# A change to a kernel

A Trainium2 kernel in raw Bass. Each change is traced through the code before it is run; then its result is given, and at the end why.

## The inputs

From the reference program:

~~~python
kernel_name = 'mk_xattn_seq_d4_seqx_r8_58afd3'
~~~

The reference program's inputs, by name, type and shape:

~~~text
x: float32 [16, 256, 128]
ctx_1024: float32 [16, 1601, 128]
mask_BxS2_ff1: float32 [16, 1601]
L0_xattn_sa_wq: float32 [128, 128]
L0_xattn_sa_bq: float32 [128]
L0_xattn_sa_wk: float32 [128, 128]
L0_xattn_sa_bk: float32 [128]
L0_xattn_sa_wv: float32 [128, 128]
L0_xattn_sa_bv: float32 [128]
L0_xattn_sa_wo: float32 [128, 128]
L0_xattn_sa_bo: float32 [128]
L0_xattn_ca_wq: float32 [128, 128]
L0_xattn_ca_bq: float32 [128]
L0_xattn_ca_wk: float32 [128, 128]
L0_xattn_ca_bk: float32 [128]
L0_xattn_ca_wv: float32 [128, 128]
L0_xattn_ca_bv: float32 [128]
L0_xattn_ca_wo: float32 [128, 128]
L0_xattn_ca_bo: float32 [128]
L0_xattn_ff_w1: float32 [128, 512]
L0_xattn_ff_b1: float32 [512]
L0_xattn_ff_w2: float32 [512, 128]
L0_xattn_ff_b2: float32 [128]
L0_xattn_ln1_g: float32 [128]
L0_xattn_ln1_b: float32 [128]
L0_xattn_ln2_g: float32 [128]
L0_xattn_ln2_b: float32 [128]
L0_xattn_ln3_g: float32 [128]
L0_xattn_ln3_b: float32 [128]
L1_xattn_W_qkv: float32 [128, 384]
L1_xattn_W_self_out: float32 [128, 128]
L1_xattn_W_q: float32 [128, 128]
L1_xattn_W_kv: float32 [128, 256]
L1_xattn_W_cross_out: float32 [128, 128]
L1_xattn_W1: float32 [128, 512]
L1_xattn_b1: float32 [512]
L1_xattn_W2: float32 [512, 128]
L1_xattn_b2: float32 [128]
L1_xattn_ln1_scale: float32 [128]
L1_xattn_ln1_bias: float32 [128]
L1_xattn_ln2_scale: float32 [128]
L1_xattn_ln2_bias: float32 [128]
L1_xattn_ln3_scale: float32 [128]
L1_xattn_ln3_bias: float32 [128]
L2_xattn_wq: float32 [128, 128]
L2_xattn_wk: float32 [128, 128]
L2_xattn_wv: float32 [128, 128]
L2_xattn_wo: float32 [128, 128]
L2_xattn_bo: float32 [128]
L2_xattn_ln_gamma: float32 [128]
L2_xattn_ln_beta: float32 [128]
L3_xattn_gamma: float32 [128]
L3_xattn_beta: float32 [128]
~~~

## The kernel

This version passes the check below. Parts that the changes do not touch are left out, as marked.

~~~python
from contextlib import ExitStack
import concourse.bass as bass
from concourse import mybir
F32 = mybir.dt.float32
BF16 = mybir.dt.bfloat16
ALU = mybir.AluOpType
ACT = mybir.ActivationFunctionType
AX_X = mybir.AxisListType.X
B, SQ, SK, D = 16, 256, 1601, 128
H, DK = 16, 8
FF = 512
QT = SQ // 128
NPAIR = H // 2
SCALE = float(DK) ** -0.5
NEG = -1.0e9
VW = DK + 1
QW = 32
SELF, CROSS = 0, 1
KIND = [SELF, CROSS, SELF, CROSS, CROSS]
NP_ = len(KIND)
CAUSAL, MASKED = 2, 4
HAS_FF = {1, 3}
K_PART = [0, 0, 0, 1, 1, 2]
Q_PART = [0, 1, 2, 0, 1, 0]
HEAD_ROWS = 8 * len(K_PART)
MASK_ROW = 2 * HEAD_ROWS
MAX_ROW = 128 - 3
KEYS = {SELF: SQ, CROSS: SK}
GROUPS = {SELF: [[0, 1]], CROSS: [[0, 1, 2, 3], [4, 5, 6, 7], [8, 9, 10, 11], [12]]}
KCHUNK = {SELF: [(0, 256)], CROSS: [(0, 400), (400, 400), (800, 400), (1200, 401)]}
VCHUNK = GROUPS
MAX_LAG = 6
UNIT_LAG = 2
PRING = 4
def tile_rows(kind, t):
    return min(128, KEYS[kind] - 128 * t)
def units(p):
    return [(h, g) for h in range(H) for g in range(len(GROUPS[KIND[p]]))]
def post_tasks(p):
    t = {2: ["sel3"], 3: ["tsu0", "tsu1"], 4: ["tat"], 5: ["op"]}
    if p == 0:
        t[6] = ["lnA"]
        t[9] = ["outR", "tT"]
    elif p == 1:
        t[6] = ["lnA"]
        t[8] = ["tX", "f0", "f1"]
        t[10] = ["ff"]
        t[11] = ["lnB"]
        t[13] = ["outR", "lnC"]
        t[15] = ["tT"]
    elif p == 2:
        t[6] = ["outR", "lnC"]
        t[9] = ["tT"]
    elif p == 3:
        t[6] = ["lnA"]
        t[8] = ["tX", "f0", "f1"]
        t[10] = ["ff"]
        t[12] = ["outR", "tT"]
    else:
        t[3].append("phik")
        t[6] = ["lnA"]
        t[7] = ["kv"]
        t[8] = ["tX", "phiq"]
        t[10] = ["la"]
        t[11] = ["lnC"]
        t[13] = ["outR"]
    return t
def prep_tasks(p):
    if KIND[p] == SELF:
        return {0: ["q", "k0"], 1: ["v0", "qsplit", "ksplit", "spread"]}
    return {0: ["q", "k0", "k1"], 1: ["qsplit", "k2", "k3"], 2: ["ksplit", "spread", "v0"], 3: ["v1"], 4: ["v2", "v3"]}
def schedule(m, n, o):
    out = []
    prep = prep_tasks(n) if n is not None else {}
    post = post_tasks(o) if o is not None else {}
    lag = [("o", u) for u in range(len(units(o)))][-UNIT_LAG:] if o is not None else []
    for s in range(H):
        if s == 0:
            out.append(("load_res", None))
        others = [(x, "n") for x in prep.get(s, [])] + [(x, "o") for x in post.get(s, [])]
        who, h = ("m", H - MAX_LAG + s) if s < MAX_LAG else ("n", s - MAX_LAG)
        mp = m if who == "m" else n
        maxima = []
        if mp is not None:
            if h % 4 == 0 and h > 0:
                maxima.append(("mt", who, h // 4 - 1))
            if KIND[mp] == CROSS:
                maxima += [("mx", who, h, i, c) for i in range(QT) for c in range(4)]
                if h % 4 == 3:
                    maxima.append(("nm", who, h // 4))
            else:
                maxima.append(("mx", who, h, 0, 0))
        if s == MAX_LAG and m is not None:
            maxima.insert(0, ("mt", "m", H // 4 - 1))
        mine = [("m", s * len(GROUPS[KIND[m]]) + g) for g in range(len(GROUPS[KIND[m]]))] if m is not None else []
        steps = max(1, len(mine))
        side = maxima[:]
        for g in range(steps):
            if mine:
                out.append(("st",) + mine[g])
                lag.append(mine[g])
            k = -(-len(side) // (steps - g))
            half = (k + 1) // 2
            out += side[:half]
            if lag and (mine and len(lag) > UNIT_LAG or not mine):
                out.append(("pv",) + lag.pop(0))
            out += side[half:k]
            side = side[k:]
            r = -(-len(others) // (steps - g))
            out += [(x[0], x[1]) for x in others[:r]]
            others = others[r:]
        if m is not None and s in (6, 10, 14):
            out.append(("sel%d" % ((s - 6) // 4), "m"))
        if s == 7:
            out.append(("load_next", None))
    return out
def is_work(t):
    name = t[0]
    return name in ("q", "mx", "mt", "tat", "op", "tX", "tT", "ff", "f0", "f1", "kv", "la") or \
        name[:3] in ("sel", "tsu") or name[:2] in ("k0", "k1", "k2", "k3", "v0", "v1", "v2", "v3")
def kinds(i):
    f = lambda j: j // B if 0 <= j < NP_ * B else None
    return f(i), f(i + 1), f(i - 1)
def ln_labels(x):
    return [f"{x}.{y}" for y in ("s0", "s1", "a0", "a1", "n0", "n1")]
def dve_order(p):
    out = []
    for s in sorted(post_tasks(p)):
        for t in post_tasks(p)[s]:
            if t == "sel3":
                out += ["sel3"]
            elif t in ("tsu0", "tsu1"):
                out += ["rec" + t[3], "att" + t[3]]
            elif t == "op":
                out += ["res"]
            elif t[:2] == "ln":
                out += ln_labels(t)
            elif t in ("ff", "phik", "phiq"):
                out += [t]
            elif t == "la":
                out += ["lad", "lar", "la0", "la1"]
    return out
# ... lines 143 to 155 left out
def act_order(p):
    out = []
    for s in sorted(post_tasks(p)):
        for t in post_tasks(p)[s]:
            if t in ("tat", "tX", "tT", "kv"):
                out += [t]
            elif t in ("f0", "f1"):
                out += [t + "a", t + "b"]
            elif t in ("phik", "phiq"):
                out += [t + ".exp"]
    return out
class Job:
    def __init__(self, p, b, par):
        self.p, self.b, self.par = p, b, par
class JobSem:
    def __init__(self, sem, count):
        self.sem, self.count = sem, count
        self.base = [sum(B * c for c in count[:p]) for p in range(len(count))]
    def wait(self, eng, job, k):
        if isinstance(job.b, int):
            v = self.base[job.p] + self.count[job.p] * job.b + k
            assert v > 0
        else:
            v = job.b * self.count[job.p] + (self.base[job.p] + k)
        eng.wait_ge(self.sem, v)
class WaitsApart:
    def __init__(self, eng, tick):
        self.eng, self.tick = eng, tick
    def wait_ge(self, sem, value):
        self.eng.wait_ge(sem, value)
        self.eng.sem_inc(self.tick, 1)
class Ring:
    def __init__(self, ready, free):
        self.ready, self.free = ready, free
        self.start = {}
        at = [0, 0]
        for i in range(-1, NP_ * B + 1):
            self.start[i] = tuple(at)
            n = sum(is_work(t) for t in schedule(*kinds(i)))
            at = [at[0] + (n + 1) // 2, at[1] + n // 2]
    def value(self, it, w, k):
        if isinstance(it.i, int):
            return self.start[it.i][w] + k
        first = it.p * B + 2
        per = self.start[first + 1][w] - self.start[first][w]
        return it.b * per + (self.start[first][w] - 2 * per + k)
    def fill(self, eng, it, n):
        w, k = n % 2, n // 2
        if not (isinstance(it.i, int) and self.start[it.i][w] + k == 0):
            eng.wait_ge(self.free[w], self.value(it, w, k))
    def take(self, eng, it, n):
        eng.wait_ge(self.ready[n % 2], self.value(it, n % 2, n // 2 + 1))
class Iteration:
    def __init__(self, i, p=None, b=None, par=None):
        self.i, self.p, self.b = i, p, b
        if i is not None:
            m, n, o = kinds(i)
            self.m = Job(m, i % B, i % 2) if m is not None else None
            self.n = Job(n, (i + 1) % B, (i + 1) % 2) if n is not None else None
            self.o = Job(o, (i - 1) % B, (i - 1) % 2) if o is not None else None
            self.after = i + 2 < NP_ * B and Job((i + 2) // B, (i + 2) % B, i % 2) or None
        else:
            m = n = o = p
            self.m, self.n, self.o = Job(p, b, par), Job(p, b + 1, 1 - par), Job(p, b - 1, 1 - par)
            self.after = None
        self.tasks = schedule(m, n, o)
    def job(self, c):
        return {"m": self.m, "n": self.n, "o": self.o}[c]
def iterations(eng, run):
    run(Iteration(-1))
    for p in range(NP_):
        run(Iteration(p * B))
        run(Iteration(p * B + 1))
        with eng.Fori(0, (B - 4) // 2) as turn:
            run(Iteration(None, p, 2 * turn + 2, 0))
            run(Iteration(None, p, 2 * turn + 3, 1))
        for i in range(B - 2, B):
            run(Iteration(p * B + i))
    run(Iteration(NP_ * B))
def build(nc, t, out):
    with ExitStack() as ctx:
        def sb(name, shape, dt=F32):
            return ctx.enter_context(nc.sbuf_tensor(name, shape, dt))
        def sem(name):
            return ctx.enter_context(nc.semaphore(name))
        score_bank = [ctx.enter_context(nc.psum_tensor(f"score_bank{i}", [128, 4 * SQ], F32)) for i in range(2)]
        out_bank = [ctx.enter_context(nc.psum_tensor(f"out_bank{i}", [128, 512], F32)) for i in range(2)]
        work = [ctx.enter_context(nc.psum_tensor(f"work{i}", [128, 512], F32)) for i in range(2)]
        res_d = [t["x"]] + [nc.dram_tensor(f"res{p}", [B, SQ, D], F32).ap() for p in range(1, NP_)]
        src_d = [t["xT"]] + [nc.dram_tensor(f"src{p}", [B, D, SQ], F32).ap() for p in range(1, NP_)]
        amask_d = nc.dram_tensor("amask", [B, 3, SK], BF16).ap()
        kp_d = [nc.dram_tensor(f"k_parts{i}", [3, D, SK], BF16).ap() for i in range(2)]
        qp_d = [nc.dram_tensor(f"q_parts{i}", [3, D, SQ], BF16).ap() for i in range(2)]
        weights = []
        def weight(name, src, n):
            w = sb(name, [128, n])
            weights.append((w[:], src))
            return w
# ... lines 254 to 282 left out
        def row(name, src):
            r = sb(name, [128, D])
            weights.append((r[:], src.partition_broadcast(128)))
            return r
# ... lines 287 to 314 left out
        vx = [sb(f"vx{i}", [128, 13, H, VW]) for i in range(2)]
        part_max = sb("part_max", [128, 2, QT, 4, 4])
        neg_max = sb("neg_max", [128, 2, QT, 4])
        nmt = sb("nmt", [4, 2, SQ])
        nmt_rest = sb("nmt_rest", [4, 2, SQ])
        nmt_part = sb("nmt_part", [4, 2, 3, SQ], BF16)
        probs = sb("probs", [128, PRING, 4 * SQ])
        head_out = sb("head_out", [128, 8, SQ])
        quad_out = sb("quad_out", [128, 4, SQ])
        recip = sb("recip", [128, QT, H])
        att = sb("att", [128, QT, D])
        att_t = sb("att_t", [128, SQ])
        res = sb("res", [128, QT, D])
# ... lines 328 to 339 left out
        phiq = sb("phiq", [128, SQ])
        la_rec = sb("la_rec", [128, 2, QT])
        def per_kind(a, c):
            return [c if KIND[p] == CROSS else a for p in range(NP_)]
        nk = per_kind(1, 4)
        nu = [len(units(p)) for p in range(NP_)]
        loaded = sem("loaded")
        setup_pool, setup_dve, setup_act = sem("setup_pool"), sem("setup_dve"), sem("setup_act")
        setup_dma = sem("setup_dma")
        src_loaded = JobSem(sem("src_loaded"), [16] * NP_)
        ctx_loaded = JobSem(sem("ctx_loaded"), per_kind(0, 16))
        mask_loaded = JobSem(sem("mask_loaded"), [0, 0, 0, 0, 16])
        ctxn_loaded = JobSem(sem("ctxn_loaded"), [0, 0, 0, 0, 32])
# ... lines 353 to 361 left out
        q_stored = JobSem(sem("q_stored"), [16] * NP_)
        k_stored = JobSem(sem("k_stored"), [16] * NP_)
        max_ready = JobSem(sem("max_ready"), per_kind(0, 4))
        max_turned = JobSem(sem("max_turned"), [8] * NP_)
        max_split = JobSem(sem("max_split"), [12] * NP_)
        max_sent = [JobSem(sem(f"max_sent{i}"), [16 * 6] * NP_) for i in range(2)]
        scores_ready = JobSem(sem("scores_ready"), nu)
        probs_ready = JobSem(sem("probs_ready"), nu)
        probs_used = JobSem(sem("probs_used"), nu)
        head_copied = JobSem(sem("head_copied"), [H] * NP_)
        heads_added = JobSem(sem("heads_added"), [4] * NP_)
        quad_copied = JobSem(sem("quad_copied"), [3] * NP_)
        post_v = JobSem(sem("post_v"), [len(dve_order(p)) for p in range(NP_)])
        post_g = JobSem(sem("post_g"), [len(pool_order(p)) for p in range(NP_)])
        post_a = JobSem(sem("post_a"), [len(act_order(p)) for p in range(NP_)])
        src_stored = JobSem(sem("src_stored"), [16] * 4 + [0])
        res_stored = JobSem(sem("res_stored"), [16] * NP_)
        ring = Ring([sem("work_ready0"), sem("work_ready1")], [sem("work_free0"), sem("work_free1")])
        def V(eng, job, label):
            post_v.wait(eng, job, dve_order(job.p).index(label) + 1)
        def G(eng, job, label):
            post_g.wait(eng, job, pool_order(job.p).index(label) + 1)
        def A(eng, job, label):
            post_a.wait(eng, job, act_order(job.p).index(label) + 1)
        weights.append((key_mask[0:B, :], t["mask"]))
        n_weights = len(weights)
        tick = sem("tick")
        def apart(eng):
            eng.sem_inc(tick, 1)
        def parts_by_head(stored, part, a, width):
            return stored[part].rearrange("(p s d) n -> s d p n", s=2, d=DK)[a][:, :, 0:width]
        def x_of(p, where):
            return {"lnA": (xa, ya), "lnB": (xa, ya), "lnC": ((ya if p == 1 else xa), zc)}[where]
# ... lines 395 to 409 left out
        def final(p):
            return {0: (ya, ya), 1: (ya, zc), 2: (xa, zc), 3: (xa, xa), 4: (zc, None)}[p]
        def prev_any(job):
            if isinstance(job.b, int):
                j = job.p * B + job.b - 1
                return Job(j // B, j % B, j % 2) if j >= 0 else None
            return Job(job.p, job.b - 1, 1 - job.par)
        def val(s, job, k):
            return job.b * s.count[job.p] + (s.base[job.p] + k)
        def prev_job(it, c):
            if c == "m":
                return it.o
            j = it.o
            if isinstance(j.b, int):
                return Job((j.p * B + j.b - 1) // B, (j.b - 1) % B, 1 - j.par) if j.p * B + j.b > 0 else None
            return Job(j.p, j.b - 1, 1 - j.par)
        block = ctx.enter_context(nc.Block())
        @block.sync
        def _(sp):
# ... lines 429 to 449 left out
            def run(it):
                for task in it.tasks:
                    name = task[0]
                    if name == "load_res":
                        if it.o is not None:
                            o = it.o
                            if not (isinstance(o.b, int) and o.b == 0 and o.p == 0):
                                V(waits, prev_any(o), "res")
                            if o.p > 0:
                                res_stored.wait(waits, Job(o.p - 1, o.b, 0), 16)
                            sp.dma_start(res[:], res_d[o.p][o.b].rearrange("(i q) d -> q i d", q=128))\
                                .then_inc(res_loaded.sem, 16)
                            if o.p == 4:
                                if not (isinstance(o.b, int) and o.b == 0):
                                    A(waits, prev_any(o), "kv")
                                full = SK // 128
                                sp.dma_start(ctx_n[:, 0:full, 0:D], t["ctx"][o.b][0:full * 128, :]
# ... lines 467 to 473 left out
                        else:
                            load_job(Job(it.p, it.b + 2, it.m.par), False)
                    elif name == "spread":
                        n = it.n
                        width = KEYS[KIND[n.p]]
                        if it.o is not None:
                            scores_ready.wait(waits, it.o, len(units(it.o.p)))
                        q_split.wait(waits, n, 3)
                        q_ready.wait(waits, n, 2)
                        sp.dma_start(qp_d[n.par].rearrange("c r n -> r c n"), q_part[:]).then_inc(q_stored.sem, 16)
                        k_split.wait(waits, n, k_split.count[n.p])
                        k_ready.wait(waits, n, k_ready.count[n.p])
                        sp.dma_start(kp_d[n.par][:, :, 0:width].rearrange("c r n -> r c n"), k_part[:, :, 0:width])\
                            .then_inc(k_stored.sem, 16)
                        q_stored.wait(waits, n, 16)
                        for r, part in enumerate(Q_PART):
                            for a in range(2):
                                sp.dma_start(qx[n.par][HEAD_ROWS * a + 8 * r:HEAD_ROWS * a + 8 * r + 8, a::2, :],
                                             parts_by_head(qp_d[n.par], part, a, SQ)).then_inc(q_spread.sem, 16)
                        k_stored.wait(waits, n, 16)
                        for r, part in enumerate(K_PART):
                            for a in range(2):
                                sp.dma_start(kx[n.par][HEAD_ROWS * a + 8 * r:HEAD_ROWS * a + 8 * r + 8, :, 0:width],
                                             parts_by_head(kp_d[n.par], part, a, width)).then_inc(k_spread.sem, 16)
                        if n.p == MASKED:
                            sp.dma_start(kx[n.par][MASK_ROW:MASK_ROW + 3, :, :],
                                         amask_d[n.b].unsqueeze(1).to_broadcast([3, NPAIR, SK])).then_inc(k_spread.sem, 16)
                    elif name == "mt":
                        job, quad = it.job(task[1]), task[2]
                        max_split.wait(waits, job, 3 * quad + 3)
                        max_turned.wait(waits, job, 2 * quad + 2)
                        for c in range(3):
                            sp.dma_start(qx[job.par][MAX_ROW + c:MAX_ROW + c + 1, 4 * quad:4 * quad + 4, :],
                                         nmt_part[0:4, quad % 2, c, :]).then_inc(max_sent[quad % 2].sem, 16)
                    elif name == "outR":
                        o = it.o
                        tile, _ = final(o.p)
                        final_ready(waits, o)
                        dst = out if o.p == 4 else res_d[o.p + 1]
                        sp.dma_start(dst[o.b].rearrange("(i q) d -> q i d", q=128), tile[:])\
                            .then_inc(res_stored.sem, 16)
                    elif name == "tT":
                        A(waits, it.o, "tT")
                        sp.dma_start(src_d[it.o.p + 1][it.o.b], yt[:]).then_inc(src_stored.sem, 16)
            def final_ready(eng, o):
                if o.p == 0:
                    G(eng, o, "lnA.b")
                elif o.p == 1:
                    G(eng, o, "lnB.b")
                elif o.p == 2:
                    V(eng, o, "res")
                elif o.p == 3:
                    G(eng, o, "b2")
                else:
                    G(eng, o, "lnC.b")
            iterations(sp, run)
            res_stored.wait(waits, Job(4, B - 1, 1), 16)
            src_stored.wait(waits, Job(3, B - 1, 1), 16)
        @block.tensor
        def _(pe):
# ... lines 534 to 536 left out
            def run(it):
                n_work = 0
                for task in it.tasks:
                    name = task[0]
                    bank = None
                    if is_work(task):
                        ring.fill(pe, it, n_work)
                        w = n_work % 2
                        bank = work[w]
                        n_work += 1
                    if name == "st":
                        job, u = it.m, task[2]
                        h, g = units(job.p)[u]
                        kind = KIND[job.p]
                        if g == 0 and h % 4 == 0:
                            max_sent[(h // 4) % 2].wait(pe, job, 48 * (h // 8) + 48)
                        if u >= 2:
                            probs_ready.wait(pe, job, u - 1)
                        elif it.o is not None:
                            probs_ready.wait(pe, it.o, len(units(it.o.p)) + u - 1)
                        dst = score_bank[u % 2]
                        ks = kx[job.par]
                        for j, tl in enumerate(GROUPS[kind][g]):
                            rows = tile_rows(kind, tl)
                            o_ = dst[0:rows, j * SQ:(j + 1) * SQ]
                            last = nc.tensor.matmul(o_, ks[:, h // 2, 128 * tl:128 * tl + rows], qx[job.par][:, h, :],
                                                    start=True, stop=job.p != CAUSAL)
                            if job.p == CAUSAL:
                                last = nc.tensor.matmul(o_, ident_bf[:], causal_k[:, tl, :], start=False, stop=True)
                        last.then_inc(scores_ready.sem, 1)
                    elif name == "pv":
                        job, u = it.job(task[1]), task[2]
# ... lines 569 to 572 left out
                            v_ready.wait(pe, job, v_ready.count[job.p])
                        if g == 0:
                            if h >= 2:
                                head_copied.wait(pe, job, h - 1)
                            elif prev is not None:
                                head_copied.wait(pe, prev, H - 1 + h)
                        probs_ready.wait(pe, job, u + 1)
                        tiles = GROUPS[kind]
                        n_tiles = sum(len(x) for x in tiles)
                        for j, tl in enumerate(tiles[g]):
                            rows = tile_rows(kind, tl)
                            quad = tl % 4
                            last = nc.tensor.matmul(out_bank[h % 2][32 * quad:32 * quad + VW, 0:SQ],
                                                    vx[job.par][0:rows, tl, h, :], probs[0:rows, u % PRING, j * SQ:(j + 1) * SQ],
                                                    start=tl < 4, stop=tl + 4 >= n_tiles, tile_position=(0, 32 * quad))
                        last.then_inc(probs_used.sem, 1)
                    elif name == "q":
                        n = it.n
                        src_loaded.wait(pe, n, 16)
                        nc.tensor.matmul(bank[:, 0:SQ], wq[n.p][:], src_t[:], start=True, stop=True).then_inc(ring.ready[w], 1)
                    elif name[0] == "k" and name[1:].isdigit():
                        n, c = it.n, int(name[1])
# ... lines 595 to 598 left out
                        s = ctx_t if kind == CROSS else src_t
                        nc.tensor.matmul(bank[:, 0:k], wk[n.p][:], s[:, a:a + k], start=True, stop=True).then_inc(ring.ready[w], 1)
                    elif name[0] == "v":
                        n, c = it.n, int(name[1])
                        kind = KIND[n.p]
                        s = ctx_t if kind == CROSS else src_t
                        for j, tl in enumerate(VCHUNK[kind][c]):
                            rows = tile_rows(kind, tl)
                            last = nc.tensor.matmul(bank[0:rows, j * D:(j + 1) * D], s[:, 128 * tl:128 * tl + rows], wv[n.p][:],
                                                    start=True, stop=True)
                        last.then_inc(ring.ready[w], 1)
                        if c == len(VCHUNK[kind]) - 1:
                            pe.wait_ge(ring.ready[w], ring.value(it, w, (n_work - 1) // 2 + 1))
                            pe.sem_inc(qkv_done.sem, 1)
                    elif name == "mx":
                        job, h, i, c = it.job(task[1]), task[2], task[3], task[4]
                        kind = KIND[job.p]
                        if h == 0 and i == 0 and c == 0:
                            q_spread.wait(pe, job, 192)
# ... lines 618 to 623 left out
                        else:
                            for i in range(QT):
# ... lines 626 to 628 left out
                                if job.p == CAUSAL:
                                    last = nc.tensor.matmul(o_, ident_bf[:], causal_q[:, i, :], start=False, stop=True)
                        last.then_inc(ring.ready[w], 1)
                    elif name == "mt":
                        job, quad = it.job(task[1]), task[2]
                        if KIND[job.p] == CROSS:
                            max_ready.wait(pe, job, quad + 1)
                        else:
                            for x in range(2):
                                pe.wait_ge(ring.free[x], ring.value(it, x, (n_work - x) // 2))
                        for i in range(QT):
                            last = nc.tensor.transpose(bank[0:4, 128 * i:128 * i + 128], neg_max[:, quad % 2, i, :], ident[:])
                        last.then_inc(ring.ready[w], 1)
                    elif name[:3] == "sel":
                        job, quad = it.job(task[1]), int(name[3])
                        head_copied.wait(pe, job, 4 * quad + 4)
                        apart(pe)
                        q = 32 * min(4, KEYS[KIND[job.p]] // 128)
                        for j in range(4):
                            last = nc.tensor.matmul(bank[32 * j:32 * j + 32, 0:SQ], quad_sum[0:q, :], head_out[0:q, (4 * quad + j) % 8, :],
                                                    start=True, stop=True, tile_position=(0, 32 * j))
                        last.then_inc(ring.ready[w], 1)
                    elif name[:3] == "tsu":
                        i = int(name[3])
                        V(pe, it.o, "sel3")
                        for q in range(4):
                            last = nc.tensor.transpose(bank[:, 128 * q:128 * q + 128], quad_out[:, q, 128 * i:128 * i + 128], ident[:])
                        last.then_inc(ring.ready[w], 1)
                    elif name == "tat":
                        for i in range(QT):
                            V(pe, it.o, f"att{i}")
                            last = nc.tensor.transpose(bank[:, 128 * i:128 * i + 128], att[:, i, :], ident[:])
                        last.then_inc(ring.ready[w], 1)
                    elif name == "op":
                        A(pe, it.o, "tat")
                        for i in range(QT):
                            last = nc.tensor.matmul(bank[:, D * i:D * i + D], att_t[:, 128 * i:128 * i + 128], wo[it.o.p][:],
                                                    start=True, stop=True)
                        last.then_inc(ring.ready[w], 1)
                    elif name in ("tX", "tT"):
                        p = it.o.p
# ... lines 670 to 678 left out
                    elif name in ("f0", "f1"):
                        A(pe, it.o, "tX")
                        for j in range(2):
                            c = 2 * int(name[1]) + j
                            last = nc.tensor.matmul(bank[:, SQ * j:SQ * j + SQ], ff1[it.o.p][:, 128 * c:128 * c + 128], yt[:],
                                                    start=True, stop=True)
                        last.then_inc(ring.ready[w], 1)
                    elif name == "ff":
                        A(pe, it.o, "f1b")
                        for i in range(QT):
                            for c in range(FF // 128):
                                last = nc.tensor.matmul(bank[:, D * i:D * i + D], hid[:, c, 128 * i:128 * i + 128], ff2[it.o.p][:, c, :],
                                                        start=c == 0, stop=c == FF // 128 - 1)
                        last.then_inc(ring.ready[w], 1)
                    elif name == "kv":
                        V(pe, it.o, "phik")
                        for tl in range(13):
                            rows = tile_rows(CROSS, tl)
                            last = nc.tensor.matmul(bank[:, 0:D + 1], phi[0:rows, tl, :], ctx_n[0:rows, tl, :], start=tl == 0, stop=tl == 12)
                        last.then_inc(ring.ready[w], 1)
                    elif name == "la":
                        V(pe, it.o, "phiq")
                        A(pe, it.o, "kv")
                        for i in range(QT):
                            last = nc.tensor.matmul(bank[:, 256 * i:256 * i + D + 1], phiq[:, 128 * i:128 * i + 128], kv_sb[:],
                                                    start=True, stop=True)
                        last.then_inc(ring.ready[w], 1)
            iterations(pe, run)
        @block.scalar
        def _(act):
# ... lines 709 to 712 left out
            act.wait_ge(setup_dma, 16)
            def run(it):
                n_work = 0
                for task in it.tasks:
                    name = task[0]
                    if is_work(task):
                        k_w, w = n_work, n_work % 2
                        bank = work[w]
                        n_work += 1
                    if name == "st":
                        job, u = it.m, task[2]
                        h, g = units(job.p)[u]
                        kind = KIND[job.p]
                        prev = it.o
                        scores_ready.wait(act, job, u + 1)
                        if u >= PRING:
                            probs_used.wait(act, job, u - PRING + 1)
                        elif prev is not None:
                            probs_used.wait(act, prev, len(units(prev.p)) + u - PRING + 1)
                        tiles = GROUPS[kind][g]
                        rows, cols = tile_rows(kind, tiles[-1]), SQ * len(tiles)
                        nc.scalar.activation(probs[0:rows, u % PRING, 0:cols], score_bank[u % 2][0:rows, 0:cols], ACT.Exp)\
                            .then_inc(probs_ready.sem, 1)
                    elif name == "pv":
                        job, u = it.job(task[1]), task[2]
                        h, g = units(job.p)[u]
                        n_tiles = sum(len(x) for x in GROUPS[KIND[job.p]])
                        if g == len(GROUPS[KIND[job.p]]) - 1:
                            probs_used.wait(act, job, u + 1)
                            if h % 4:
                                pass
# ... lines 744 to 749 left out
                    elif name == "q":
                        n = it.n
                        ring.take(act, it, k_w)
                        if n.p * B > 0 or not isinstance(n.b, int) or n.b > 0:
                            prev = prev_any(n)
                            q_split.wait(act, prev, 3)
                            q_spread.wait(act, prev, 192)
                        bias = colv[f"bq{n.p}"][:, 0:1] if n.p < 2 else 0.0
                        f = ACT.Identity if n.p < 2 else ACT.Copy
# ... lines 759 to 762 left out
                    elif name[0] == "k" and name[1:].isdigit():
                        n, c = it.n, int(name[1])
                        ring.take(act, it, k_w)
                        if c == 0 and (n.p * B > 0 or not isinstance(n.b, int) or n.b > 0):
                            prev = prev_any(n)
                            k_split.wait(act, prev, k_split.count[prev.p])
                            k_spread.wait(act, prev, k_spread.count[prev.p])
                        bias = colv[f"bk{n.p}"][:, 0:1] if n.p < 2 else 0.0
# ... lines 771 to 830 left out
        def _(dve):
# ... lines 832 to 857 left out
            def layer_norm(o, name):
# ... lines 859 to 868 left out
                if name == "lnA" or name == "lnC":
                    prev = prev_any(o)
                    if prev is not None:
                        res_stored.wait(dve, prev, 16)
                if name == "lnB":
                    V(dve, o, "ff")
                for i in range(QT):
                    nc.vector.tensor_scalar(y[:, i, :], x[:, i, :], mean_var[:, s, i, 0:1], rstd[:, s, i:i + 1],
                                            ALU.subtract, ALU.mult).then_inc(post_v.sem, 1)
            def run(it):
                n_work = 0
                for task in it.tasks:
                    name = task[0]
                    if is_work(task):
                        k_w, w = n_work, n_work % 2
                        bank = work[w]
                        n_work += 1
                    if name == "mx":
                        job, h, i, c = it.job(task[1]), task[2], task[3], task[4]
                        ring.take(dve, it, k_w)
                        quad, q2 = h // 4, (h // 4) % 2
# ... lines 890 to 893 left out
                        if KIND[job.p] == CROSS:
                            k = KCHUNK[CROSS][c][1]
                            nc.vector.tensor_reduce(part_max[:, q2, i, h % 4, c:c + 1], bank[:, 0:k], AX_X, ALU.max)\
                                .then_inc(ring.free[w], 1)
                        else:
                            nc.vector.tensor_reduce(neg_max[:, q2, :, h % 4:h % 4 + 1], bank[:].rearrange("p (i k) -> p i k", i=QT),
                                                    AX_X, ALU.max, negate=True).then_inc(ring.free[w], 1)
                    elif name == "nm":
                        job, quad = it.job(task[1]), task[2]
                        dve.wait_ge(ring.free[0], ring.value(it, 0, (n_work + 1) // 2))
                        dve.wait_ge(ring.free[1], ring.value(it, 1, n_work // 2))
                        nc.vector.tensor_reduce(neg_max[:, quad % 2, :, :], part_max[:, quad % 2, :, :, :], AX_X, ALU.max,
                                                negate=True).then_inc(max_ready.sem, 1)
                    elif name[0] == "v":
                        n, c = it.n, int(name[1])
                        kind = KIND[n.p]
                        ring.take(dve, it, k_w)
                        if c == 0 and it.o is not None:
                            j = it.o
                            probs_used.wait(dve, j, len(units(j.p)))
                        tiles = VCHUNK[kind][c]
                        rows = tile_rows(kind, tiles[-1])
# ... lines 916 to 1020 left out
            def step(ins):
                ins.then_inc(setup_pool, 1)
                done[0] += 1
                pool.wait_ge(setup_pool, done[0])
# ... lines 1025 to 1044 left out
            def both(v):
                return v[:].unsqueeze(1).to_broadcast([128, QT, D])
# ... lines 1047 to 1088 left out
N_SETUP_POOL = 16
N_SETUP_DVE = 19
_OUTS = [((16, 256, 128), 'float32')]
def kernel(**inputs):
# ... lines 1093 to 1103 left out
    for name, a in given.items():
        arrays[f"in_{name}_dram"] = a
        aps[name] = nc.dram_tensor(f"in_{name}_dram", a.shape, _mybir.dt.from_np(a.dtype), kind="ExternalInput").ap()
    shape, dtype = _OUTS[0]
    out = nc.dram_tensor("out_0_dram", shape, _mybir.dt.from_np(_np.dtype(dtype)), kind="ExternalOutput").ap()
# ... lines 1109 to 1112 left out
~~~

## The check

Each version is built for the chip and then run in the instruction-level simulator with its race detector on. The run must end, and the outputs must be finite and agree with the reference within bounds. A version can fail by a data race, a semaphore race, a deadlock, NaN or inf, wrong values, a read of memory that it has not written, or a refusal by the build. The simulator fills memory that was never written with NaN and refuses most reads of bytes that still belong to an earlier tile. The race detector takes semaphore waits and drains, with what follows from them, as order. Queue order serves between TensorE's matmuls and transposes, except in the row-tile case below; on another engine it does not order a compute instruction's write after an earlier compute instruction's read, whatever the distance. It also counts as data races, when nothing orders them, two engines on one PSUM bank and 32-partition quadrant, reads included; two matmuls from different row tiles of one tiling mode into one bank and quadrant; and two Pool instructions in which different Q7 cores both read or both write the same 16 partitions, the cores being counted from each operand's start partition. A wait on an engine's compute instruction covers its earlier compute instructions. Most reads of SBUF or PSUM bytes last written under another tensor's name are refused, padding included.

## Change 1, to the kernel above

~~~diff
--- before.py
+++ after.py
@@ -1,4 +1,5 @@
 from contextlib import ExitStack
+from functools import lru_cache
 import concourse.bass as bass
 from concourse import mybir
 F32 = mybir.dt.float32
@@ -26,16 +27,30 @@
 MASK_ROW = 2 * HEAD_ROWS
 MAX_ROW = 128 - 3
 KEYS = {SELF: SQ, CROSS: SK}
+STEPS = {SELF: [[0, 1]], CROSS: [[2 * s, 2 * s + 1] for s in range(6)] + [[12]]}
 GROUPS = {SELF: [[0, 1]], CROSS: [[0, 1, 2, 3], [4, 5, 6, 7], [8, 9, 10, 11], [12]]}
 KCHUNK = {SELF: [(0, 256)], CROSS: [(0, 400), (400, 400), (800, 400), (1200, 401)]}
 VCHUNK = GROUPS
 MAX_LAG = 6
-UNIT_LAG = 2
-PRING = 4
+PV_LAG = 3
+SBANKS = 3
+PRING = 8
+BANKS = 3
 def tile_rows(kind, t):
     return min(128, KEYS[kind] - 128 * t)
+@lru_cache(None)
 def units(p):
     return [(h, g) for h in range(H) for g in range(len(GROUPS[KIND[p]]))]
+@lru_cache(None)
+def steps(p):
+    return [(h, s) for h in range(H) for s in range(len(STEPS[KIND[p]]))]
+@lru_cache(None)
+def unit_of(p, v):
+    h, s = steps(p)[v]
+    return units(p).index((h, STEPS[KIND[p]][s][0] // 4))
+@lru_cache(None)
+def last_step(p, u):
+    return max(v for v in range(len(steps(p))) if unit_of(p, v) == u)
 def post_tasks(p):
     t = {2: ["sel3"], 3: ["tsu0", "tsu1"], 4: ["tat"], 5: ["op"]}
     if p == 0:
@@ -67,13 +82,20 @@
     return t
 def prep_tasks(p):
     if KIND[p] == SELF:
-        return {0: ["q", "k0"], 1: ["v0", "qsplit", "ksplit", "spread"]}
+        return {0: ["q", "k0"], 1: ["qsplit", "ksplit", "spread"], 3: ["v0"]}
     return {0: ["q", "k0", "k1"], 1: ["qsplit", "k2", "k3"], 2: ["ksplit", "spread", "v0"], 3: ["v1"], 4: ["v2", "v3"]}
+@lru_cache(None)
 def schedule(m, n, o):
     out = []
     prep = prep_tasks(n) if n is not None else {}
     post = post_tasks(o) if o is not None else {}
-    lag = [("o", u) for u in range(len(units(o)))][-UNIT_LAG:] if o is not None else []
+    lag = []
+    if o is not None:
+        lag = [("o", u, last_step(o, u) - len(steps(o)) + PV_LAG) for u in range(len(units(o)))]
+        lag = [x for x in lag if x[2] >= 0]
+    if m is not None:
+        lag += [("m", u, last_step(m, u) + PV_LAG) for u in range(len(units(m)))]
+        lag = [x for x in lag if x[2] < len(steps(m))]
     for s in range(H):
         if s == 0:
             out.append(("load_res", None))
@@ -92,21 +114,26 @@
                 maxima.append(("mx", who, h, 0, 0))
         if s == MAX_LAG and m is not None:
             maxima.insert(0, ("mt", "m", H // 4 - 1))
-        mine = [("m", s * len(GROUPS[KIND[m]]) + g) for g in range(len(GROUPS[KIND[m]]))] if m is not None else []
-        steps = max(1, len(mine))
+        mine = []
+        if m is not None:
+            per = len(STEPS[KIND[m]])
+            mine = list(range(s * per, s * per + per))
+        turns = max(1, len(mine))
         side = maxima[:]
-        for g in range(steps):
+        for g in range(turns):
             if mine:
-                out.append(("st",) + mine[g])
-                lag.append(mine[g])
-            k = -(-len(side) // (steps - g))
+                out.append(("st", "m", mine[g]))
+            k = -(-len(side) // (turns - g))
             half = (k + 1) // 2
             out += side[:half]
-            if lag and (mine and len(lag) > UNIT_LAG or not mine):
-                out.append(("pv",) + lag.pop(0))
+            if mine:
+                while lag and lag[0][2] <= mine[g]:
+                    out.append(("pv",) + lag.pop(0)[:2])
+            elif lag:
+                out.append(("pv",) + lag.pop(0)[:2])
             out += side[half:k]
             side = side[k:]
-            r = -(-len(others) // (steps - g))
+            r = -(-len(others) // (turns - g))
             out += [(x[0], x[1]) for x in others[:r]]
             others = others[r:]
         if m is not None and s in (6, 10, 14):
@@ -188,11 +215,14 @@
     def __init__(self, ready, free):
         self.ready, self.free = ready, free
         self.start = {}
-        at = [0, 0]
+        at = [0] * BANKS
         for i in range(-1, NP_ * B + 1):
             self.start[i] = tuple(at)
             n = sum(is_work(t) for t in schedule(*kinds(i)))
-            at = [at[0] + (n + 1) // 2, at[1] + n // 2]
+            at = [a + self.fills(w, n) for w, a in enumerate(at)]
+    @staticmethod
+    def fills(w, n):
+        return (n - w + BANKS - 1) // BANKS
     def value(self, it, w, k):
         if isinstance(it.i, int):
             return self.start[it.i][w] + k
@@ -200,11 +230,11 @@
         per = self.start[first + 1][w] - self.start[first][w]
         return it.b * per + (self.start[first][w] - 2 * per + k)
     def fill(self, eng, it, n):
-        w, k = n % 2, n // 2
+        w, k = n % BANKS, n // BANKS
         if not (isinstance(it.i, int) and self.start[it.i][w] + k == 0):
             eng.wait_ge(self.free[w], self.value(it, w, k))
     def take(self, eng, it, n):
-        eng.wait_ge(self.ready[n % 2], self.value(it, n % 2, n // 2 + 1))
+        eng.wait_ge(self.ready[n % BANKS], self.value(it, n % BANKS, n // BANKS + 1))
 class Iteration:
     def __init__(self, i, p=None, b=None, par=None):
         self.i, self.p, self.b = i, p, b
@@ -238,9 +268,9 @@
             return ctx.enter_context(nc.sbuf_tensor(name, shape, dt))
         def sem(name):
             return ctx.enter_context(nc.semaphore(name))
-        score_bank = [ctx.enter_context(nc.psum_tensor(f"score_bank{i}", [128, 4 * SQ], F32)) for i in range(2)]
+        score_bank = [ctx.enter_context(nc.psum_tensor(f"score_bank{i}", [128, 2 * SQ], F32)) for i in range(SBANKS)]
         out_bank = [ctx.enter_context(nc.psum_tensor(f"out_bank{i}", [128, 512], F32)) for i in range(2)]
-        work = [ctx.enter_context(nc.psum_tensor(f"work{i}", [128, 512], F32)) for i in range(2)]
+        work = [ctx.enter_context(nc.psum_tensor(f"work{i}", [128, 512], F32)) for i in range(BANKS)]
         res_d = [t["x"]] + [nc.dram_tensor(f"res{p}", [B, SQ, D], F32).ap() for p in range(1, NP_)]
         src_d = [t["xT"]] + [nc.dram_tensor(f"src{p}", [B, D, SQ], F32).ap() for p in range(1, NP_)]
         amask_d = nc.dram_tensor("amask", [B, 3, SK], BF16).ap()
@@ -318,7 +348,7 @@
         nmt = sb("nmt", [4, 2, SQ])
         nmt_rest = sb("nmt_rest", [4, 2, SQ])
         nmt_part = sb("nmt_part", [4, 2, 3, SQ], BF16)
-        probs = sb("probs", [128, PRING, 4 * SQ])
+        probs = sb("probs", [128, PRING, 2 * SQ])
         head_out = sb("head_out", [128, 8, SQ])
         quad_out = sb("quad_out", [128, 4, SQ])
         recip = sb("recip", [128, QT, H])
@@ -343,6 +373,7 @@
             return [c if KIND[p] == CROSS else a for p in range(NP_)]
         nk = per_kind(1, 4)
         nu = [len(units(p)) for p in range(NP_)]
+        ns = [len(steps(p)) for p in range(NP_)]
         loaded = sem("loaded")
         setup_pool, setup_dve, setup_act = sem("setup_pool"), sem("setup_dve"), sem("setup_act")
         setup_dma = sem("setup_dma")
@@ -365,8 +396,8 @@
         max_turned = JobSem(sem("max_turned"), [8] * NP_)
         max_split = JobSem(sem("max_split"), [12] * NP_)
         max_sent = [JobSem(sem(f"max_sent{i}"), [16 * 6] * NP_) for i in range(2)]
-        scores_ready = JobSem(sem("scores_ready"), nu)
-        probs_ready = JobSem(sem("probs_ready"), nu)
+        scores_ready = JobSem(sem("scores_ready"), ns)
+        probs_ready = JobSem(sem("probs_ready"), ns)
         probs_used = JobSem(sem("probs_used"), nu)
         head_copied = JobSem(sem("head_copied"), [H] * NP_)
         heads_added = JobSem(sem("heads_added"), [4] * NP_)
@@ -376,7 +407,7 @@
         post_a = JobSem(sem("post_a"), [len(act_order(p)) for p in range(NP_)])
         src_stored = JobSem(sem("src_stored"), [16] * 4 + [0])
         res_stored = JobSem(sem("res_stored"), [16] * NP_)
-        ring = Ring([sem("work_ready0"), sem("work_ready1")], [sem("work_free0"), sem("work_free1")])
+        ring = Ring([sem(f"work_ready{w}") for w in range(BANKS)], [sem(f"work_free{w}") for w in range(BANKS)])
         def V(eng, job, label):
             post_v.wait(eng, job, dve_order(job.p).index(label) + 1)
         def G(eng, job, label):
@@ -477,7 +508,7 @@
                         n = it.n
                         width = KEYS[KIND[n.p]]
                         if it.o is not None:
-                            scores_ready.wait(waits, it.o, len(units(it.o.p)))
+                            scores_ready.wait(waits, it.o, ns[it.o.p])
                         q_split.wait(waits, n, 3)
                         q_ready.wait(waits, n, 2)
                         sp.dma_start(qp_d[n.par].rearrange("c r n -> r c n"), q_part[:]).then_inc(q_stored.sem, 16)
@@ -541,22 +572,22 @@
                     bank = None
                     if is_work(task):
                         ring.fill(pe, it, n_work)
-                        w = n_work % 2
+                        w = n_work % BANKS
                         bank = work[w]
                         n_work += 1
                     if name == "st":
-                        job, u = it.m, task[2]
-                        h, g = units(job.p)[u]
+                        job, v = it.m, task[2]
+                        h, g = steps(job.p)[v]
                         kind = KIND[job.p]
                         if g == 0 and h % 4 == 0:
                             max_sent[(h // 4) % 2].wait(pe, job, 48 * (h // 8) + 48)
-                        if u >= 2:
-                            probs_ready.wait(pe, job, u - 1)
+                        if v >= SBANKS:
+                            probs_ready.wait(pe, job, v - SBANKS + 1)
                         elif it.o is not None:
-                            probs_ready.wait(pe, it.o, len(units(it.o.p)) + u - 1)
-                        dst = score_bank[u % 2]
+                            probs_ready.wait(pe, it.o, max(x for x in range(ns[it.o.p]) if x % SBANKS == v) + 1)
+                        dst = score_bank[v % SBANKS]
                         ks = kx[job.par]
-                        for j, tl in enumerate(GROUPS[kind][g]):
+                        for j, tl in enumerate(STEPS[kind][g]):
                             rows = tile_rows(kind, tl)
                             o_ = dst[0:rows, j * SQ:(j + 1) * SQ]
                             last = nc.tensor.matmul(o_, ks[:, h // 2, 128 * tl:128 * tl + rows], qx[job.par][:, h, :],
@@ -576,14 +607,15 @@
                                 head_copied.wait(pe, job, h - 1)
                             elif prev is not None:
                                 head_copied.wait(pe, prev, H - 1 + h)
-                        probs_ready.wait(pe, job, u + 1)
+                        probs_ready.wait(pe, job, last_step(job.p, u) + 1)
                         tiles = GROUPS[kind]
                         n_tiles = sum(len(x) for x in tiles)
-                        for j, tl in enumerate(tiles[g]):
+                        for tl in tiles[g]:
                             rows = tile_rows(kind, tl)
+                            v, j = h * len(STEPS[kind]) + tl // 2, tl % 2
                             quad = tl % 4
                             last = nc.tensor.matmul(out_bank[h % 2][32 * quad:32 * quad + VW, 0:SQ],
-                                                    vx[job.par][0:rows, tl, h, :], probs[0:rows, u % PRING, j * SQ:(j + 1) * SQ],
+                                                    vx[job.par][0:rows, tl, h, :], probs[0:rows, v % PRING, j * SQ:(j + 1) * SQ],
                                                     start=tl < 4, stop=tl + 4 >= n_tiles, tile_position=(0, 32 * quad))
                         last.then_inc(probs_used.sem, 1)
                     elif name == "q":
@@ -608,7 +640,7 @@
                                                     start=True, stop=True)
                         last.then_inc(ring.ready[w], 1)
                         if c == len(VCHUNK[kind]) - 1:
-                            pe.wait_ge(ring.ready[w], ring.value(it, w, (n_work - 1) // 2 + 1))
+                            pe.wait_ge(ring.ready[w], ring.value(it, w, (n_work - 1) // BANKS + 1))
                             pe.sem_inc(qkv_done.sem, 1)
                     elif name == "mx":
                         job, h, i, c = it.job(task[1]), task[2], task[3], task[4]
@@ -634,8 +666,8 @@
                         if KIND[job.p] == CROSS:
                             max_ready.wait(pe, job, quad + 1)
                         else:
-                            for x in range(2):
-                                pe.wait_ge(ring.free[x], ring.value(it, x, (n_work - x) // 2))
+                            for x in range(BANKS):
+                                pe.wait_ge(ring.free[x], ring.value(it, x, ring.fills(x, n_work - 1)))
                         for i in range(QT):
                             last = nc.tensor.transpose(bank[0:4, 128 * i:128 * i + 128], neg_max[:, quad % 2, i, :], ident[:])
                         last.then_inc(ring.ready[w], 1)
@@ -716,22 +748,20 @@
                 for task in it.tasks:
                     name = task[0]
                     if is_work(task):
-                        k_w, w = n_work, n_work % 2
+                        k_w, w = n_work, n_work % BANKS
                         bank = work[w]
                         n_work += 1
                     if name == "st":
-                        job, u = it.m, task[2]
-                        h, g = units(job.p)[u]
-                        kind = KIND[job.p]
-                        prev = it.o
-                        scores_ready.wait(act, job, u + 1)
-                        if u >= PRING:
-                            probs_used.wait(act, job, u - PRING + 1)
-                        elif prev is not None:
-                            probs_used.wait(act, prev, len(units(prev.p)) + u - PRING + 1)
-                        tiles = GROUPS[kind][g]
-                        rows, cols = tile_rows(kind, tiles[-1]), SQ * len(tiles)
-                        nc.scalar.activation(probs[0:rows, u % PRING, 0:cols], score_bank[u % 2][0:rows, 0:cols], ACT.Exp)\
+                        job, v = it.m, task[2]
+                        h, g = steps(job.p)[v]
+                        scores_ready.wait(act, job, v + 1)
+                        if v >= PRING:
+                            probs_used.wait(act, job, unit_of(job.p, v - PRING) + 1)
+                        elif it.o is not None:
+                            probs_used.wait(act, it.o, unit_of(it.o.p, ns[it.o.p] + v - PRING) + 1)
+                        tiles = STEPS[KIND[job.p]][g]
+                        rows, cols = tile_rows(KIND[job.p], tiles[-1]), SQ * len(tiles)
+                        nc.scalar.activation(probs[0:rows, v % PRING, 0:cols], score_bank[v % SBANKS][0:rows, 0:cols], ACT.Exp)\
                             .then_inc(probs_ready.sem, 1)
                     elif name == "pv":
                         job, u = it.job(task[1]), task[2]
@@ -880,7 +910,7 @@
                 for task in it.tasks:
                     name = task[0]
                     if is_work(task):
-                        k_w, w = n_work, n_work % 2
+                        k_w, w = n_work, n_work % BANKS
                         bank = work[w]
                         n_work += 1
                     if name == "mx":
@@ -900,8 +930,8 @@
                                                     AX_X, ALU.max, negate=True).then_inc(ring.free[w], 1)
                     elif name == "nm":
                         job, quad = it.job(task[1]), task[2]
-                        dve.wait_ge(ring.free[0], ring.value(it, 0, (n_work + 1) // 2))
-                        dve.wait_ge(ring.free[1], ring.value(it, 1, n_work // 2))
+                        for x in range(BANKS):
+                            dve.wait_ge(ring.free[x], ring.value(it, x, ring.fills(x, n_work)))
                         nc.vector.tensor_reduce(neg_max[:, quad % 2, :, :], part_max[:, quad % 2, :, :, :], AX_X, ALU.max,
                                                 negate=True).then_inc(max_ready.sem, 1)
                     elif name[0] == "v":
~~~

### Trace

1. The diff in order.
   - Import of `lru_cache`.
   - New tables and constants: `STEPS`, `PV_LAG=3`, `SBANKS=3`, `PRING=8`, `BANKS=3`, and helpers `steps`, `unit_of`, `last_step`. `units` and `schedule` are cached.
   - `prep_tasks`: for SELF, `v0` moves from s=1 to s=3.
   - `schedule`: `pv` tasks carry a due step, and `st` tasks number steps instead of units.
   - `Ring`: three banks, with `fills`.
   - PSUM: `score_bank` 3 x [128,512], `work` x 3. `probs` is [128,8,512].
   - `scores_ready` and `probs_ready` count `ns`; `probs_used` still counts `nu`.
   - SP `spread`: waits for `ns[it.o.p]`.
   - PE: `st`, `pv`, last `v`, `mt`. ACT: `st`. DVE: `mx` bank choice and `nm`.

2. Space. PSUM per partition before: 2x4096 + 2x2048 + 2x2048 = 16384 bytes. After: 3x2048 + 2x2048 + 3x2048 = 16384 bytes, which is the Trainium skill's eight 2 KiB banks exactly. `probs` is 8x512 = 4096 elements, as 4x1024 was. Each score matmul covers 256 fp32 at column 0 or 256, inside one bank. In the CAUSAL job, the j=1 `start=True` clears bits of the bank after the j=0 group has ended; by the skill's PSUM page only bits are cleared, and nothing accumulates into j=0 afterwards.

3. Step tables. CROSS has steps [0,1] ... [10,11], [12], so 7 per head and ns=112; SELF has 1 per head and ns=16. `unit_of` gives units 0,0,1,1,2,2,3 from first tiles 0,2,4,6,8,10,12. `pv` reads step `h*7 + tl//2`, half `tl%2`: tile 12 gives step 6, half 0, where `st` wrote it with 65 rows and 256 columns. SELF tiles 0 and 1 give step h, halves 0 and 1. The exp reads 128 rows by 512 columns where both tiles were written with 128 rows. No unwritten bytes are read.

4. Score bank reuse. PE at v>=3 waits for `probs_ready` v-2, so steps 0..v-3 are done; step v-3 held the same bank. At v=50 that is 48, covering step 47, and 47%3 = 50%3 = 2. Across jobs, 16 steps: v=0 waits for 16 (step 15), v=1 for 14 (step 13), v=2 for 15 (step 14). With 112: steps 111, 109, 110 have residues 0, 1, 2. The `max(x...)` expression finds these although neither 16 nor 112 is a multiple of 3. Closed.

5. Probs ring. Slot v%8. At v=8 ACT waits for the unit of step 0; at CROSS v=20 for the unit of step 12 (h=1, s=5, unit 6), value 7. Across jobs it takes step ns+v-8; 16 and 112 are both multiples of 8, so the slot agrees. Does ACT wait on a `pv` that PE has not reached? The unit holding step v-8 ends by v-7 and is due by v-4, ahead of `st` v in PE order. No cycle there.

6. The due list. With o SELF: due = last-16+3, keeping u=13,14,15 at 0,1,2. For m SELF, u=12 is due at 15, kept since 15<16, and 13 (due 16) passes to the next iteration. With CROSS, head 15 units end at 106,108,110,111; dues 109,111,113,114. Units 60 and 61 stay in m, 62 and 63 appear in o with dues 1 and 2. Each unit is issued once, in order. In the last iteration m is None, and the `elif lag` branch pops 62 at s=0 and 63 at s=1.

7. Selection tasks. Are heads copied before `sel`? In SELF, `sel0` ends s=6 and needs head 3, due at 6, emitted earlier in s=6. `sel1` at 10 needs head 7 (due 10), `sel2` at 14 needs head 11 (due 14). `sel3` at s=2 of the next iteration needs head 15, due 2; `others` are emitted after the `pv`. It fits exactly. For head_out reuse, head 8 has its pv at s=11 after `sel0`; head 12 at s=15 after `sel1`; head 0 at s=3 after the previous `sel2`; head 4 at s=7 after `sel3`. The waits before the ACT copy are left out, but any wait on these sels meets tasks already issued. CROSS heads finish at step 2 of the following head, which is earlier.

8. Moved `v0`. `vx[n.par]` is the buffer of o. DVE waits for `probs_used` of all o units at c==0. Old position s=1 would have put `v0` before `pv` of o's last unit at s=2. At s=3 the matmul follows it. For n CROSS with m SELF (p0 to p1), `v0` is at s=2 within `others`, after `pv` u=15 in the same turn. When m is CROSS, o's pvs are at turns 1 and 2 of s=0. `load_next` is at s=7, after the last `v` has raised `qkv_done`. No circular wait.

9. Ring of three. `fills(w,n)=(n-w+2)//3`: n=4 gives 2,1,1. Correct. `fill` for n=7: bank 1, k=2, waits for free value start+2, both earlier fills. `take` waits for ready 3. In `Fori`, start[first] + (b-2)*per agrees for b=2..13, since every such iteration has kinds (p,p,p). `mt` runs after `n_work` was increased, so `fills(x, n_work-1)` counts works before it; for its own bank this equals the k that `fill` waited for. `nm` is no work task and uses `fills(x, n_work)`, covering all previous `mx` results. The last `v` waits for k+1 with k=(n_work-1)//3.

10. Semaphore races on `free[w]`: ACT and DVE both increment it, but fill k+1 waits for k+1 frees, so successive increments on one bank are serialised through PE and the consumer's `take`. `probs_ready` comes from ACT alone, `scores_ready` and `probs_used` from PE alone.

11. Order formerly implied by two banks: a take of work n implied that n-2 was freed; now n-3. Printed users of DVE results do not lean on it: `nm` and the SELF `mt` wait on all banks, the CROSS `mt` waits for `max_ready`, and `tsu`, `tat`, `op`, `ff`, `kv` and `la` use post semaphores. Overwrites of buffers PE read are covered because a wait on a PE compute instruction covers its earlier compute instructions, and `qkv_done`, a `sem_inc`, is raised behind PE's own wait for its last `v`. The waits in DVE `mx` before rewriting `neg_max`, and parts of the ACT and DVE bodies, are left out and cannot be judged.

12. Other waits. `spread` waits for `scores_ready` of all 16 or 112 steps of o before overwriting `qx` and `kx` of that parity. `out_bank` still waits for `head_copied` h-1 at g==0, and ACT raises it at an earlier `pv`. The cached `schedule` list is only iterated in printed code; the renamed `turns` avoids hiding `steps()`. `pv` at g=3 waits for `probs_ready` last_step+1 = 7h+7, matching the exp of tile 12.

13. Weighing. Every engine's wait at a task points to an earlier task of the shared order, counts agree at first, middle and last trips, and PSUM fits exactly. The riskiest new access is the exp into `probs[v % PRING]` across jobs, closed by `probs_used.wait(act, it.o, unit_of(it.o.p, ns[it.o.p] + v - PRING) + 1)`. The remaining risk is a left-out line that leaned on two work banks. The forecast is a pass.

Verdict before the run: it passes the check (chance of passing: 82 in 100).

### Result

The version passed the check.

## Why change 1 passed

A near version deadlocked:

~~~text
DeadlockException: Deadlock detected!
simulate(): machine quiescent with 7 timeline(s) still parked — deadlock:
  Core 0: ACT waits for PE, PE waits for ACT.
  The program has branches, so an instruction said to be still to come may never run.
  Core 0: ACT is stuck at I-29004 (EventSemaphore, just before kernel.py:810): work_ready2 (Sem138) is 14 and must be >= 15. PE I-3776 (Matmult, kernel.py:666) would add 1, but comes 2 instructions after I-3774, where PE is stuck; 1020 more instructions would add to it.
[cut]
~~~

From that version to this one:

~~~diff
--- before.py
+++ after.py
@@ -1,3 +1,4 @@
 from contextlib import ExitStack
+from functools import lru_cache
 import concourse.bass as bass
 from concourse import mybir
@@ -38,11 +39,15 @@
 def tile_rows(kind, t):
     return min(128, KEYS[kind] - 128 * t)
+@lru_cache(None)
 def units(p):
     return [(h, g) for h in range(H) for g in range(len(GROUPS[KIND[p]]))]
+@lru_cache(None)
 def steps(p):
     return [(h, s) for h in range(H) for s in range(len(STEPS[KIND[p]]))]
+@lru_cache(None)
 def unit_of(p, v):
     h, s = steps(p)[v]
     return units(p).index((h, STEPS[KIND[p]][s][0] // 4))
+@lru_cache(None)
 def last_step(p, u):
     return max(v for v in range(len(steps(p))) if unit_of(p, v) == u)
@@ -78,6 +83,7 @@
 def prep_tasks(p):
     if KIND[p] == SELF:
-        return {0: ["q", "k0"], 1: ["v0", "qsplit", "ksplit", "spread"]}
+        return {0: ["q", "k0"], 1: ["qsplit", "ksplit", "spread"], 3: ["v0"]}
     return {0: ["q", "k0", "k1"], 1: ["qsplit", "k2", "k3"], 2: ["ksplit", "spread", "v0"], 3: ["v1"], 4: ["v2", "v3"]}
+@lru_cache(None)
 def schedule(m, n, o):
     out = []
~~~

The riskiest place is the start of `v0` for a SELF job. On DVE, `probs_used.wait(dve, j, len(units(j.p)))` needs all 16 units of the previous job. With `PV_LAG = 3`, `pv` of unit 15 is due at s=2. In that same turn `mt` is emitted before it, as the first half of `side`, and PE's SELF `mt` waits on `ring.free[x]` for every earlier work task.

The near version had `v0` at s=1, before that `mt`. PE at `mt` needs `v0`'s bank freed, DVE's `v0` needs `pv` 15, and `pv` 15 stands behind `mt` on PE.

The numbers fit iteration 1. Bank 2 starts at 13, `k0` makes 14, and `mt`, work 5, makes 15. This is the message's `work_ready2` at 14, needing 15, with the second transpose two instructions past the stuck wait. ACT likely waits to take `mt`. The message names ACT and PE and is cut, so DVE's part comes from the code.

The line `3: ["v0"]` puts `v0` after `pv` 15. The earlier kernel was protected by `UNIT_LAG = 2`, which issued `pv` 15 at s=1 ahead of `v0`. The deciding rule is the code's own waits against each engine's program order.

On a chip. No chip run of this version is shown, and a pass in the simulator leaves that open.

The trace in hindsight. The forecast was right. Step 8 decided it: it saw that s=1 "would have put `v0` before `pv` of o's last unit at s=2" and that s=3 follows it. It never joined this to the all-bank wait in `mt`, which step 9 counted correctly, so the cycle itself went unnamed.

Step 8 is false in "When m is CROSS, o's pvs are at turns 1 and 2 of s=0": with o SELF, units 13, 14 and 15 come at turns 0, 1 and 2.

Steps 7, 11 and 13 left the waits before ACT's head copy, the DVE `mx` waits and two-bank habits in omitted lines open; the pass settles these for the simulator.

To carry over. When a pipeline lag grows, check each consumer that waits for the last delayed task against every all-banks wait emitted before that task; here the next job's `v0` was moved behind the last `pv`, past the SELF `mt`.
